# Linear attention and top-2 MoE: phase-one per-step instruction order rearranged on all four compute engines

A Trainium2 kernel in raw Bass, reviewed for correctness before it was run.

## The reference

~~~python
import numpy as np
import jax
import jax.numpy as jnp
def _softmax(x, axis=-1):
    return jax.nn.softmax(x, axis=axis)
def _gelu(x):
    return jax.nn.gelu(x, approximate=True)
def _silu(x):
    return jax.nn.silu(x)
def _sigmoid(x):
    return jax.nn.sigmoid(x)
def _layernorm(x, axis=-1, eps=1e-05):
    m = jnp.mean(x, axis=axis, keepdims=True)
    v = jnp.var(x, axis=axis, keepdims=True)
    return (x - m) / jnp.sqrt(v + eps)
def _scatter_add(tgt, idx, src, axis=0):
    return tgt.at[idx].add(src)
def _segment_sum(src, seg, n):
    return jax.ops.segment_sum(src, seg, n)
kernel_name = 'mk_seq_preln_d1_jaxref_r8_e18716'
def setup_inputs(seed: int=0):
    np.random.seed(seed)
    _w = jnp.asarray
    def _L0_attn_setup():
        import jax, jax.numpy as jnp
        import numpy as np
        B, N, E = (4, 512, 256)
        H_DIM = 256
        HEADS = 16
        DH = H_DIM // HEADS
        LN_EPS = 1e-05
        def _heads(t):
            b, n, _ = t.shape
            return t.reshape(b, n, HEADS, DH).transpose(0, 2, 1, 3)
        def _layernorm(x, g, b):
            mu = jnp.mean(x, axis=-1, keepdims=True)
            var = jnp.mean(jnp.square(x - mu), axis=-1, keepdims=True)
            return (x - mu) * jax.lax.rsqrt(var + LN_EPS) * g + b
        key = jax.random.key(seed)
        ks = jax.random.split(key, 10)
        s = 1.0 / np.sqrt(E)
        so = 1.0 / np.sqrt(H_DIM)
        return {'x': jax.random.normal(ks[0], (B, N, E), jnp.float32), 'Wqk': jax.random.normal(ks[1], (E, H_DIM), jnp.float32) * s, 'bqk': jnp.zeros((H_DIM,), jnp.float32), 'Wv': jax.random.normal(ks[2], (E, H_DIM), jnp.float32) * s, 'bv': jnp.zeros((H_DIM,), jnp.float32), 'Wu': jax.random.normal(ks[3], (E, H_DIM), jnp.float32) * s, 'bu': jnp.zeros((H_DIM,), jnp.float32), 'Wo': jax.random.normal(ks[4], (H_DIM, E), jnp.float32) * so, 'bo': jnp.zeros((E,), jnp.float32), 'ln_g': jnp.ones((H_DIM,), jnp.float32), 'ln_b': jnp.zeros((H_DIM,), jnp.float32)}
    _L0_attn_in = _L0_attn_setup()
    def _L0_ffn_setup():
        import jax, jax.numpy as jnp
        import numpy as np
        NUM_EXPERTS = 8
        TOP_K = 2
        EMB = 256
        MLP = 512
        B, S = (4, 128)
        key = jax.random.key(seed)
        ks = jax.random.split(key, 5)
        scale_x = 1.0
        return {'x': jax.random.normal(ks[0], (B, S, EMB), dtype=jnp.float32), 'gate_kernel': jax.random.normal(ks[1], (EMB, NUM_EXPERTS), dtype=jnp.float32) / np.sqrt(EMB), 'w0_kernel': jax.random.normal(ks[2], (NUM_EXPERTS, EMB, MLP), dtype=jnp.float32) / np.sqrt(EMB), 'w1_kernel': jax.random.normal(ks[3], (NUM_EXPERTS, EMB, MLP), dtype=jnp.float32) / np.sqrt(EMB), 'wo_kernel': jax.random.normal(ks[4], (NUM_EXPERTS, MLP, EMB), dtype=jnp.float32) / np.sqrt(MLP)}
    _L0_ffn_in = _L0_ffn_setup()
    _d = {'L0_attn_x': _L0_attn_in['x'], 'L0_attn_Wqk': _L0_attn_in['Wqk'], 'L0_attn_bqk': _L0_attn_in['bqk'], 'L0_attn_Wv': _L0_attn_in['Wv'], 'L0_attn_bv': _L0_attn_in['bv'], 'L0_attn_Wu': _L0_attn_in['Wu'], 'L0_attn_bu': _L0_attn_in['bu'], 'L0_attn_Wo': _L0_attn_in['Wo'], 'L0_attn_bo': _L0_attn_in['bo'], 'L0_attn_ln_g': _L0_attn_in['ln_g'], 'L0_attn_ln_b': _L0_attn_in['ln_b'], 'L0_ffn_gate_kernel': _L0_ffn_in['gate_kernel'], 'L0_ffn_w0_kernel': _L0_ffn_in['w0_kernel'], 'L0_ffn_w1_kernel': _L0_ffn_in['w1_kernel'], 'L0_ffn_wo_kernel': _L0_ffn_in['wo_kernel']}
    _x0 = _d['L0_attn_x']
    _d['L0_attn_x'] = jax.random.normal(jax.random.fold_in(jax.random.key(seed), 1), (4, 512, 256), dtype=_x0.dtype)
    del _x0
    return _d
def reference(L0_attn_x, L0_attn_Wqk, L0_attn_bqk, L0_attn_Wv, L0_attn_bv, L0_attn_Wu, L0_attn_bu, L0_attn_Wo, L0_attn_bo, L0_attn_ln_g, L0_attn_ln_b, L0_ffn_gate_kernel, L0_ffn_w0_kernel, L0_ffn_w1_kernel, L0_ffn_wo_kernel):
    def _L0_attn_ref(x, Wqk, bqk, Wv, bv, Wu, bu, Wo, bo, ln_g, ln_b):
        import jax, jax.numpy as jnp
        import numpy as np
        B, N, E = (4, 512, 256)
        H_DIM = 256
        HEADS = 16
        DH = H_DIM // HEADS
        LN_EPS = 1e-05
        def _heads(t):
            b, n, _ = t.shape
            return t.reshape(b, n, HEADS, DH).transpose(0, 2, 1, 3)
        def _layernorm(x, g, b):
            mu = jnp.mean(x, axis=-1, keepdims=True)
            var = jnp.mean(jnp.square(x - mu), axis=-1, keepdims=True)
            return (x - mu) * jax.lax.rsqrt(var + LN_EPS) * g + b
        q = x @ Wqk + bqk
        k = x @ Wqk + bqk
        v = jax.nn.silu(x @ Wv + bv)
        u = jax.nn.silu(x @ Wu + bu)
        q = jax.nn.elu(_heads(q))
        kh = jax.nn.elu(_heads(k))
        vh = _heads(v)
        kv = jnp.einsum('bhnd,bhne->bhde', kh, vh)
        out = jnp.einsum('bhnd,bhde->bhne', q, kv)
        out = out.transpose(0, 2, 1, 3).reshape(x.shape[0], x.shape[1], H_DIM)
        out = _layernorm(out, ln_g, ln_b)
        out = u * out
        return out @ Wo + bo
    def _L0_ffn_ref(x, gate_kernel, w0_kernel, w1_kernel, wo_kernel):
        import jax, jax.numpy as jnp
        import numpy as np
        NUM_EXPERTS = 8
        TOP_K = 2
        EMB = 256
        MLP = 512
        B, S = (4, 128)
        gate_logits = jnp.einsum('bsd,de->bse', x, gate_kernel)
        top_k_weights, top_k_indices = jax.lax.top_k(gate_logits, TOP_K)
        top_k_weights = jax.nn.softmax(top_k_weights.astype(jnp.float32), axis=-1).astype(x.dtype)
        one_hot = jax.nn.one_hot(top_k_indices, NUM_EXPERTS, dtype=x.dtype)
        combine = jnp.einsum('bsk,bske->bse', top_k_weights, one_hot)
        h0 = jnp.einsum('bsd,edm->bsem', x, w0_kernel)
        h1 = jnp.einsum('bsd,edm->bsem', x, w1_kernel)
        inter = jax.nn.silu(h0) * h1
        out = jnp.einsum('bse,bsem,emd->bsd', combine, inter, wo_kernel)
        return out
    x = L0_attn_x
    x = x + _L0_attn_ref(_layernorm(x, axis=-1), L0_attn_Wqk, L0_attn_bqk, L0_attn_Wv, L0_attn_bv, L0_attn_Wu, L0_attn_bu, L0_attn_Wo, L0_attn_bo, L0_attn_ln_g, L0_attn_ln_b)
    x = x + _L0_ffn_ref(_layernorm(x, axis=-1), L0_ffn_gate_kernel, L0_ffn_w0_kernel, L0_ffn_w1_kernel, L0_ffn_wo_kernel)
    return x
_drawn_inputs = setup_inputs
def setup_inputs(seed=0):
    import zlib
    import numpy as np
    out = dict(_drawn_inputs(seed))
    spreads = {'L0_attn_bqk': (0.0, 0.1),
     'L0_attn_bv': (0.0, 0.1),
     'L0_attn_bu': (0.0, 0.1),
     'L0_attn_bo': (0.0, 0.1),
     'L0_attn_ln_g': (1.0, 0.2),
     'L0_attn_ln_b': (0.0, 0.1)}
    factors = {}
    for name, (base, spread) in spreads.items():
        noise = np.random.default_rng([zlib.crc32(name.encode()), seed]).standard_normal(out[name].shape)
        drawn = base * np.exp(spread * noise) if base else spread * noise
        out[name] = jnp.asarray(drawn.astype(out[name].dtype))
    for name, factor in factors.items():
        out[name] = (out[name] * factor).astype(out[name].dtype)
    return out
~~~

## The kernel before

This version passed the check below.

Parts that the change does not touch are left out, as marked.

~~~python
import concourse.bass as bass
from concourse import mybir
from contextlib import ExitStack
def linear_attention_then_top2_moe(nc, x, Wqk, bqk, Wv, bv, Wu, bu, Wo, bo, ln_g, ln_b, gate, w0, w1, wo, out):
    f32, f16, bf16, i32 = mybir.dt.float32, mybir.dt.float16, mybir.dt.bfloat16, mybir.dt.int32
    ALU, ACT, AX = mybir.AluOpType, mybir.ActivationFunctionType, mybir.AxisListType
    P = 128
    T, E = x.shape
    EXPERTS, _, MLP = w0.shape
    TILES = T // P
    PER = 4
    GROUPS = TILES // PER
    DH = 16
    KT = E // P
    MT = MLP // P
    EPS = 1e-5
    TOP = 2
    REGION = T + P
    SPARE = EXPERTS * REGION
    BLOCKS = (TOP * T + EXPERTS * (P - 1)) // P
    XW, WW, IW = 256.0, 256.0, 64.0
    HI, LO, COMB, TOK, ROW = 0, E // 2, E, E + EXPERTS, E + 16
    CH = 1024
    NCH = 3
    EW = NCH * CH
    sent = nc.dram_tensor("sent", (SPARE + P, ROW), f32).ap()
    ctx = ExitStack()
    with ctx:
        def sb(name, shape, dt):
            return ctx.enter_context(nc.sbuf_tensor(name, shape, dt))
        def pb(name, shape, dt):
            return ctx.enter_context(nc.psum_tensor(name, shape, dt))
        def sem(name):
            return ctx.enter_context(nc.semaphore(name))
# ... lines 35 to 55 left out
        BC = 4 * E // P
# ... lines 57 to 76 left out
        QR = 8
# ... lines 78 to 127 left out
        SL = 4
# ... lines 129 to 249 left out
        CONST_STEPS = 19
# ... lines 251 to 257 left out
        GROUP = [(0, 4), (4, 4), (8, 4), (12, 2), (14, 2)]
        FIRST_STEP, STEPS = -1, TILES + 13
        NCHUNK = NCH * EXPERTS
        def live(i):
            return 0 <= i < TILES
        def chunks_of(i):
            each = [2] + [1] * 12 + [0] * 2 + [1] * 10
            assert sum(each) == NCHUNK
            return range(sum(each[:i + 1]), sum(each[:i + 2]))
        def stats_of(i):
            j = i - 5
            return [j] if 0 <= j < TILES - PER else list(range(j, TILES)) if j == TILES - PER else []
        def routed(i, lag):
            for n, (t0, nt) in enumerate(GROUP):
                if t0 + nt - 1 == i - lag:
# ... lines 273 to 277 left out
        def _(sp):
# ... lines 279 to 312 left out
            for n in range(QR):
                sp.wait_ge(s_sent[n], 16 * TOP * TILES // QR)
            def load(j, slot):
                off = sp.value_load(boff_i[0:1, bass.ds(j, 1)], min_val=0, max_val=SPARE)
# ... lines 317 to 328 left out
        def _(pool):
# ... lines 330 to 332 left out
            g.memset(before[:], 1.0).then_inc(s_const, 1)
            g.memset(headmask[:], 0.5).then_inc(s_const, 1)
            g.memset(neghalf[:], -0.5).then_inc(s_const, 1)
            pool.wait_ge(s_const, 5)
            g.affine_select(out=ident[:], in_=ident[:], compare_op=ALU.not_equal, fill=1.0, base=0,
                            pattern=[[-1, P]], channel_multiplier=1).then_inc(s_const, 1)
            g.affine_select(out=ident16[:], in_=ident16[:], compare_op=ALU.not_equal, fill=1.0, base=0,
                            pattern=[[-1, P]], channel_multiplier=1).then_inc(s_const, 1)
            g.affine_select(out=before[:], in_=before[:], compare_op=ALU.is_gt, fill=0.0, base=0,
                            pattern=[[1, P]], channel_multiplier=-1).then_inc(s_const, 1)
            hm = headmask[:].rearrange("p (k a c) -> p k a c", k=KT, c=DH)
            g.affine_select(out=hm, in_=hm, compare_op=ALU.is_ge, fill=0.0, base=0,
                            pattern=[[0, KT], [-DH, P // DH], [0, DH]], channel_multiplier=1).then_inc(s_const, 1)
            def ln1_scale(n):
                at_ = slice(PER * n, PER * n + PER)
                pool.wait_ge(s_ve1, n + 1)
                g.tensor_tensor(rs1[:, at_], ve1[:, at_], neghalf[:, 0:PER], ALU.pow).then_inc(s_rs1, 1)
                pool.wait_ge(s_rs1, 3 * n + 1)
                g.tensor_tensor(nm1[:, at_], mv1[:, at_, 0], rs1[:, at_], ALU.mult).then_inc(s_rs1, 1)
                pool.wait_ge(s_rs1, 3 * n + 2)
                g.tensor_scalar(nm1[:, at_], nm1[:, at_], -1.0, 1.0, ALU.mult, ALU.mult).then_inc(s_rs1, 1)
            ln1_scale(0)
            pool.wait_ge(s_const, 9)
            g.affine_select(out=hm, in_=hm, compare_op=ALU.is_ge, fill=0.0, base=DH - 1,
                            pattern=[[0, KT], [DH, P // DH], [0, DH]], channel_multiplier=-1).then_inc(s_const, 1)
            g.iota(desc[:], [[0, PER], [-1, EXPERTS]], base=EXPERTS, channel_multiplier=0,
                   allow_small_or_imprecise_dtypes=True).then_inc(s_const, 1)
            g.iota(region0[:], [[0, PER], [REGION, EXPERTS]], base=0, channel_multiplier=0,
                   allow_small_or_imprecise_dtypes=True).then_inc(s_const, 1)
            g.iota(thresholds[:], [[0, EXPERTS], [P, TILES]], base=0, channel_multiplier=0,
                   allow_small_or_imprecise_dtypes=True).then_inc(s_const, 1)
            g.iota(blockno[:], [[1, BLOCKS], [0, EXPERTS]], base=0, channel_multiplier=0,
                   allow_small_or_imprecise_dtypes=True).then_inc(s_const, 1)
            g.iota(block128[:], [[P, BLOCKS]], base=0, channel_multiplier=0,
                   allow_small_or_imprecise_dtypes=True).then_inc(s_const, 1)
            g.iota(tokno[:], [[P, TILES]], base=0, channel_multiplier=1).then_inc(s_const, 1)
            g.memset(padrows[:], 0.0).then_inc(s_const, 1)
            pool.wait_ge(s_const, 17)
            g.iota(padrows[:, TOK:TOK + 1].bitcast(i32), [[0, 1]], base=T, channel_multiplier=1).then_inc(s_const, 1)
            g.memset(rows[:, :, TOK + 1:ROW], 0.0).then_inc(s_const, 1)
            def send(i, c):
                for n, (t0, nt) in enumerate(GROUP):
                    per = 1 if t0 < 2 * PER else 2
                    first = per * (i - (t0 + nt + 11))
                    if 0 <= first < nt:
                        pool.wait_ge(s_slots, n + 1)
                        for k in range(first, first + per):
                            g.indirect_dma_start(sent, bass.IndirectOffsetOnAxis(slots_i[:, n % 3, c, k:k + 1], 0),
                                                 rows[:, (t0 + k) % QR, :], None).then_inc(s_sent[(t0 + k) % QR], 16)
            for i in range(0, STEPS):
                if 0 <= i < GROUPS - 1:
                    ln1_scale(i + 1)
                if live(i - 8):
                    n = (i - 8) % 2
                    pool.wait_ge(s_mv3, i - 7)
                    g.tensor_scalar(ve3[:, n:n + 1], mv3[:, n, 1:2], 1.0, EPS, ALU.mult, ALU.add).then_inc(s_ve3, 1)
                    pool.wait_ge(s_ve3, i - 7)
                    g.tensor_tensor(rs3[:, n:n + 1], ve3[:, n:n + 1], neghalf[:, 0:1], ALU.pow).then_inc(s_rs3, 1)
                send(i, 0)
                js = stats_of(i)
                if js:
                    w, n = slice(js[0] % QR, js[0] % QR + len(js)), len(js)
                    pool.wait_ge(s_mv2, js[-1] + 1)
                    g.tensor_scalar(ve2[:, w], mv2[:, w, 1], 1.0, EPS, ALU.mult, ALU.add).then_inc(s_ve2, n)
                    pool.wait_ge(s_ve2, js[-1] + 1)
                    g.tensor_tensor(rs2[:, w], ve2[:, w], neghalf[:, 0:n], ALU.pow).then_inc(s_rs2, n)
                    pool.wait_ge(s_rs2, js[-1] + 1)
                    if n == 1:
                        g.tensor_scalar(nm2[:, w], mv2[:, w, 0], rs2[:, w], -1.0, ALU.mult, ALU.mult).then_inc(s_nm2, 1)
                    else:
                        g.tensor_tensor(ve2[:, w], mv2[:, w, 0], rs2[:, w], ALU.mult).then_inc(s_ve2, n)
                        pool.wait_ge(s_ve2, js[-1] + 1 + n)
                        g.tensor_scalar(nm2[:, w], ve2[:, w], -1.0, 1.0, ALU.mult, ALU.mult).then_inc(s_nm2, n)
                send(i, 1)
            for n in range(PER):
                pool.wait_ge(s_store[n], 16 * TILES // PER)
            pool.wait_ge(s_spare, 32)
            def add_block(j, slot, head):
                pool.wait_ge(s_ys, j + 1)
                if not head:
                    pool.wait_ge(s_added, 16 * j)
                pool.nop(nofuse=True)
                g.indirect_dma_start(out, bass.IndirectOffsetOnAxis(blk[slot][:, TOK:TOK + 1].bitcast(i32), 0),
                                     ys[slot], None, compute_op=ALU.add).then_inc(s_added, 16)
            add_block(0, 0, True)
            with pool.Fori(0, (BLOCKS - 3) // SL) as k:
                for r in range(SL):
                    add_block(SL * k + 1 + r, (1 + r) % SL, False)
# ... lines 421 to 423 left out
        def _(act):
            a = nc.scalar
            for src, lo_ in ((Wqk, 0), (Wv, E), (Wu, 2 * E)):
                act.dma_start(wcat[:, :, lo_:lo_ + E], src.rearrange("(k p) n -> p k n", p=P)).then_inc(s_wA, 16)
            act.dma_start(wout[:], Wo.rearrange("(k p) n -> p k n", p=P)).then_inc(s_wB, 16)
            act.dma_start(gatew[:], gate.rearrange("(k p) n -> p k n", p=P)).then_inc(s_wB, 16)
            for k in range(KT):
                for dst, src in ((gamma, ln_g), (beta, ln_b)):
                    act.dma_start(dst[:, k:k + 1], src[k * P:(k + 1) * P].rearrange("(p a) -> p a", a=1)).then_inc(s_gb, 16)
            act.wait_ge(s_const, 5)
            a.activation(warm[:], neghalf[:, 0:1], ACT.Exp).then_inc(s_warm, 1)
            def chunk_high(n):
                act.wait_ge(s_stage[n % NCH], 16 * (n // NCH + 1))
                a.activation(w_hi[:, n // NCH, n % NCH * CH:n % NCH * CH + CH], stage[:, n % NCH, :], ACT.Copy,
                             scale=WW).then_inc(s_whi, 1)
            def normalise(i):
                if live(i - 6):
                    j = i - 6
                    act.wait_ge(s_nm2, j + 1)
                    a.activation(on[:, i % 2, :], pO[j], ACT.Identity, scale=rs2[:, j % QR:j % QR + 1],
                                 bias=nm2[:, j % QR:j % QR + 1]).then_inc(s_on, 1)
            def widen(i):
                if live(i - 6):
                    if i == 6:
                        act.wait_ge(s_gbh, 2)
                    else:
                        act.wait_ge(s_y, i - 6)
                    act.wait_ge(s_YT, i - 5)
                    for k in range(KT):
                        a.activation(onT[:, k * P:(k + 1) * P], pYT[:, k * P:(k + 1) * P], ACT.Identity,
                                     scale=gamma[:, k:k + 1], bias=beta[:, k:k + 1]).then_inc(s_onT, 1)
            for i in range(FIRST_STEP, STEPS):
                if i > TILES + 1:
                    normalise(i)
                if live(i - 9):
                    if i - 9 >= QR:
                        act.wait_ge(s_sent[(i - 9) % QR], 16 * TOP)
                    act.wait_ge(s_z, i - 8)
                    a.activation(rows[:, (i - 9) % QR, HI:HI + E // 2].bitcast(f16), z[:, (i - 9) % 2, :], ACT.Copy,
                                 scale=XW).then_inc(s_hi, 1)
                if live(i):
                    act.wait_ge(s_Q, i + 1)
                    a.activation(eq[:, i % 2, :], pQ[i % 2], ACT.Exp).then_inc(s_exp, 1)
                if i > TILES + 1:
                    widen(i)
                if live(i - 9):
                    act.wait_ge(s_ZT, i - 8)
                    a.activation(zT[:], pZT, ACT.Copy).then_inc(s_zT, 1)
                n = routed(i, 11)
                if n is not None:
                    act.wait_ge(s_dm, n + 1)
                    a.activation(ex[:, 0:GROUP[n][1]], dm[:, 0:GROUP[n][1]], ACT.Exp).then_inc(s_ex, 1)
                if live(i - 1):
                    act.wait_ge(s_QT, i)
                    a.activation(qT[:, (i - 1) % QR, :], pQT[(i - 1) % 2], ACT.Copy).then_inc(s_qT, 1)
                if i <= TILES + 1:
                    normalise(i)
                if live(i + 1):
                    act.wait_ge(s_rs1, 3 * ((i + 1) // PER + 1))
                    a.activation(xn[:, (i + 1) % 2, :], xall[:, i + 1, :], ACT.Identity, scale=rs1[:, i + 1:i + 2],
                                 bias=nm1[:, i + 1:i + 2]).then_inc(s_xn, 1)
                if i <= TILES + 1:
                    widen(i)
                if live(i):
                    act.wait_ge(s_VU, i + 1)
                    a.activation(th[:, i % 2, :], pVU[i % 2], ACT.Tanh, scale=0.5).then_inc(s_tanh, 1)
                if live(i + 1):
                    act.wait_ge(s_XT, i + 2)
                    a.activation(xT[:, (i + 1) % 2, :, :].rearrange("p k t -> p (k t)"), pXT[(i + 1) % 2], ACT.Copy)\
                     .then_inc(s_xT, 1)
                for n in chunks_of(i):
                    chunk_high(n)
            act.wait_ge(s_warm, 1)
            a.activation(warm[:], neghalf[:, 0:1], ACT.Silu).then_inc(s_warm, 1)
            act.wait_ge(s_padoff, 1)
            for e in range(EXPERTS // 2):
                off = act.value_load(padoff_i[0:1, e:e + 1], min_val=0, max_val=SPARE - P)
                act.dma_start(sent[bass.ds(off, P), :], padrows[:, :]).then_inc(s_padA, 16)
            def step(j, par):
                act.wait_ge(s_H0, j + 1)
                a.activation(sil[par], pH0[par], ACT.Silu, scale=1.0 / (XW * WW)).then_inc(s_sil, 1)
                act.wait_ge(s_IT, j + 1)
                a.activation(ih[par].rearrange("p k t -> p (k t)"), pIT, ACT.Copy).then_inc(s_ih, 1)
            step(0, 0)
            with act.Fori(0, (BLOCKS - 3) // SL) as k:
                for r in range(SL):
                    step(SL * k + 1 + r, (1 + r) % 2)
# ... lines 511 to 513 left out
        def _(dve):
            v = nc.vector
            def ln1_stats(grp):
# ... lines 517 to 522 left out
                dve.wait_ge(s_mv1, PER * grp + PER)
                v.tensor_scalar(ve1[:, PER * grp:PER * grp + PER], mv1[:, PER * grp:PER * grp + PER, 1], EPS, None,
                                ALU.add).then_inc(s_ve1, 1)
            ln1_stats(0)
            dve.wait_ge(s_brow, 64)
# ... lines 528 to 539 left out
            dve.wait_ge(s_gb, 16 * 2 * KT)
            v.tensor_scalar(gamma[:], gamma[:], 0.5, None, ALU.mult).then_inc(s_gbh, 1)
            v.tensor_scalar(beta[:], beta[:], 0.5, None, ALU.mult).then_inc(s_gbh, 1)
            dve.wait_ge(s_fill, 3)
            def chunk_low(n):
                dve.wait_ge(s_whi, n + 1)
                at_ = slice(n % NCH * CH, n % NCH * CH + CH)
                v.scalar_tensor_tensor(w_lo[:, n // NCH, at_], stage[:, n % NCH, :], WW, w_hi[:, n // NCH, at_],
                                       ALU.mult, ALU.subtract).then_inc(s_wlo, 1)
            chain = [0]
            def link(ins):
# ... lines 551 to 563 left out
            def route_second(n):
# ... lines 565 to 568 left out
                link(v.tensor_reduce(m1[:, w], lg2[:, w], AX.X, ALU.max))
                v.tensor_tensor(dm[:, w], m1[:, w], m0[:, w], ALU.subtract).then_inc(s_dm, 1)
                link(v.tensor_tensor(same[:, w], lg2[:, w], wide(m1[:, w], nt), ALU.is_equal))
                link(v.tensor_tensor(first[:, w], same[:, w], desc[:, w], ALU.mult))
                link(v.tensor_reduce(k0[:, w], first[:, w], AX.X, ALU.max))
                v.tensor_tensor(oh1[:, w], first[:, w], wide(k0[:, w], nt), ALU.is_equal).then_inc(s_oh, 1)
            def route_count(n):
                nt = GROUP[n][1]
                dve.wait_ge(s_oh, 2 * n + 2)
                v.tensor_tensor(chosen[:, n % 2, 0:nt], oh0[:, 0:nt], oh1[:, 0:nt], ALU.add).then_inc(s_chosen, 1)
                dve.wait_ge(s_chosen, n + 1)
                with nc.allow_low_precision("counts up to 16 are exact in bf16"):
                    link(v.tensor_reduce(inside[:], chosen[:, n % 2, 0:nt].rearrange("p t e -> p e t"), AX.X, ALU.add))
                v.tensor_tensor(sofar[:, 1 - n % 2], sofar[:, n % 2], inside[:], ALU.add).then_inc(s_sofar, 1)
            def route_weights(n):
                t0, nt = GROUP[n]
                w = slice(0, nt)
                r = slice(t0 % QR, t0 % QR + nt)
                dve.wait_ge(s_ex, n + 1)
                link(v.tensor_scalar(dm[:, w], ex[:, w], 1.0, None, ALU.add))
                link(v.reciprocal(p0[:, w], dm[:, w]))
# ... lines 590 to 594 left out
            def route_places(n):
                nt = GROUP[n][1]
                w = slice(0, nt)
                if n >= 3:
                    for t in range(GROUP[n - 3][0], sum(GROUP[n - 3])):
                        dve.wait_ge(s_sent[t % QR], 16 * TOP * (t // QR + 1))
                dve.wait_ge(s_meta, n + 1)
                dve.wait_ge(s_R, n + 1)
                v.tensor_tensor(place[:, w], pR[:, 0:nt * EXPERTS].rearrange("p (t e) -> p t e", e=EXPERTS),
                                region0[:, w], ALU.add).then_inc(s_place, 1)
                dve.wait_ge(s_place, n + 1)
                v.tensor_tensor(c0[:, w], place[:, w], oh0[:, w], ALU.mult)
                link(v.tensor_tensor(c1[:, w], place[:, w], oh1[:, w], ALU.mult))
                v.tensor_reduce(slots[:, 0, w], c0[:, w], AX.X, ALU.add)
                link(v.tensor_reduce(slots[:, 1, w], c1[:, w], AX.X, ALU.add))
                v.tensor_copy(slots_i[:, n % 3, :, w], slots[:, :, w]).then_inc(s_slots, 1)
            def take_stats(i):
                for j in stats_of(i):
                    dve.wait_ge(s_O, j + 1)
                    v.bn_stats(st2[:, j % QR, :], pO[j]).then_inc(s_st2, 1)
                for j in stats_of(i):
                    dve.wait_ge(s_st2, j + 1)
                    v.bn_aggr(mv2[:, j % QR, :], st2[:, j % QR, :]).then_inc(s_mv2, 1)
            for i in range(0, STEPS):
                best = routed(i, 10)
                places = routed(i, 11)
                if i == 1:
                    dve.wait_ge(s_const, CONST_STEPS)
                if live(i - 10):
                    dve.wait_ge(s_G, i - 9)
                    t0 = GROUP[group_of(i - 10)][0]
                    v.tensor_copy(lg[:, i - 10 - t0, :], pG).then_inc(s_lg, 1)
                if live(i - 8):
                    if i - 8 >= PER:
                        dve.wait_ge(s_store[(i - 8) % PER], 16 * ((i - 8) // PER))
                    dve.wait_ge(s_W, i - 7)
                    n = routed(i - 1, 11)
                    if n is not None:
                        dve.wait_ge(s_R, n + 1)
                    v.tensor_tensor(x2[:, (i - 8) % PER, :], pW, xall[:, i - 8, :], ALU.add).then_inc(s_x2, 1)
                if live(i - 8):
                    dve.wait_ge(s_x2, i - 7)
                    v.bn_stats(st3[:, i % 2, :], x2[:, (i - 8) % PER, :]).then_inc(s_st3, 1)
                if live(i - 9):
                    dve.wait_ge(s_hi, i - 8)
                    r = (i - 9) % QR
                    v.scalar_tensor_tensor(rows[:, r, LO:LO + E // 2].bitcast(f16), z[:, (i - 9) % 2, :], XW,
                                           rows[:, r, HI:HI + E // 2].bitcast(f16), ALU.mult, ALU.subtract).then_inc(s_lo, 1)
                if live(i - 8):
                    dve.wait_ge(s_st3, i - 7)
                    v.bn_aggr(mv3[:, i % 2, :], st3[:, i % 2, :]).then_inc(s_mv3, 1)
                if live(i):
                    dve.wait_ge(s_exp, i + 1)
                    v.tensor_scalar(eq[:, i % 2, :], eq[:, i % 2, :], 1.0, -1.0, ALU.min, ALU.add).then_inc(s_em1, 1)
                if live(i):
                    dve.wait_ge(s_em1, i + 1)
                    v.scalar_tensor_tensor(q[:, i % 2, :], pQ[i % 2], 0.0, eq[:, i % 2, :], ALU.max, ALU.add).then_inc(s_q, 1)
                if live(i - 6):
                    dve.wait_ge(s_onT, KT * (i - 5))
                    v.tensor_tensor(yT[:, i % 2, :], onT[:], uring[:, (i - 6) % 8, :], ALU.mult).then_inc(s_y, 1)
                if live(i - 8):
                    dve.wait_ge(s_rs3, i - 7)
                    v.tensor_scalar(z[:, i % 2, :], x2[:, (i - 8) % PER, :], mv3[:, i % 2, 0:1], rs3[:, i % 2:i % 2 + 1],
                                    ALU.subtract, ALU.mult).then_inc(s_z, 1)
                if i == TILES + 1:
                    take_stats(i)
                if best is not None:
                    dve.wait_ge(s_lg, i - 9)
                    route_best(best)
                if best is not None:
                    route_second(best)
                if best is not None:
                    route_count(best)
                if places is not None:
                    route_weights(places)
                for n in chunks_of(i - 1):
                    chunk_low(n)
                if places == len(GROUP) - 1:
                    dve.wait_ge(s_C, 1)
                    link(v.tensor_copy(count[:], pC))
                    v.tensor_tensor(padoff_i[:], count[:], region0[:, 0, :], ALU.add).then_inc(s_padoff, 1)
                if places is not None:
                    route_places(places)
                if 0 <= i < GROUPS - 1:
                    ln1_stats(i + 1)
                if i % PER == 0 and 0 < i <= TILES:
                    dve.wait_ge(s_KV, i)
                    v.tensor_tensor(kv[:, (i // PER - 1) % 2, :], pKV, headmask[:], ALU.mult).then_inc(s_kv, 1)
                if live(i):
                    dve.wait_ge(s_tanh, i + 1)
                    v.scalar_tensor_tensor(vv[:, i % 2, :], th[:, i % 2, 0:E], 1.0, pVU[i % 2][:, 0:E], ALU.add, ALU.mult)\
                     .then_inc(s_v, 1)
                    v.scalar_tensor_tensor(uring[:, i % 8, :], th[:, i % 2, E:2 * E], 1.0, pVU[i % 2][:, E:2 * E], ALU.add,
                                           ALU.mult).then_inc(s_u, 1)
                if i < TILES + 1:
                    take_stats(i)
            BE = [P, BLOCKS, EXPERTS]
            link(v.tensor_tensor(over, count[:].unsqueeze(2).to_broadcast([P, EXPERTS, TILES]), thresholds[:], ALU.is_gt))
            link(v.tensor_reduce(nblk[:], over, AX.X, ALU.add))
            link(v.tensor_tensor_scan(ends[:], oneE[:], nblk[:], 0.0, ALU.mult, ALU.add))
            link(v.tensor_tensor(past, ends[:].unsqueeze(1).to_broadcast(BE), blockno[:], ALU.is_le))
            link(v.tensor_reduce(bexp, past, AX.X, ALU.add))
            link(v.tensor_tensor(past2, past, nblk[:].unsqueeze(1).to_broadcast(BE), ALU.mult))
            link(v.tensor_reduce(bstart, past2, AX.X, ALU.add))
            link(v.scalar_tensor_tensor(boff, bstart, -float(P), block128[:], ALU.mult, ALU.add))
            link(v.scalar_tensor_tensor(boff, bexp, float(REGION), boff, ALU.mult, ALU.add))
            link(v.tensor_scalar(boff_i[:], boff, float(SPARE), None, ALU.min))
            link(v.tensor_scalar(bexp_i[:], bexp, float(EXPERTS - 1), None, ALU.min))
            dve.sem_inc(s_table, 1)
            def rows_turned(j, par):
                dve.wait_ge(s_XB, j + 1)
                v.tensor_copy(xb[par], pXB).then_inc(s_xb, 1)
            def step(j, slot, head, tail):
                par = slot % 2
                dve.wait_ge(s_sil, j + 1)
                dve.wait_ge(s_H1, j + 1)
                v.scalar_tensor_tensor(inter[par], pH1[par], IW / (XW * WW), sil[par], ALU.mult, ALU.mult)\
                 .then_inc(s_inter, 1)
                if not tail:
                    rows_turned(j + 1, 1 - par)
                if not head:
                    weigh(j - 1, (slot - 1) % SL)
                dve.wait_ge(s_ih, j + 1)
# ... lines 718 to 720 left out
            def weigh(j, slot):
                e = dve.value_load(bexp_i[0:1, bass.ds(j, 1)], min_val=0, max_val=EXPERTS - 1)
                dve.wait_ge(s_Y, j + 1)
                v.tensor_scalar(ys[slot], pY[slot % 2], blk[slot][:, bass.ds(COMB + e, 1)], 1.0 / (IW * WW),
                                ALU.mult, ALU.mult).then_inc(s_ys, 1)
            rows_turned(0, 0)
            step(0, 0, True, False)
            with dve.Fori(0, (BLOCKS - 3) // SL) as k:
                for r in range(SL):
                    step(SL * k + 1 + r, (1 + r) % SL, False, False)
            step(BLOCKS - 2, (BLOCKS - 2) % SL, False, False)
            step(BLOCKS - 1, (BLOCKS - 1) % SL, False, True)
            weigh(BLOCKS - 1, (BLOCKS - 1) % SL)
        @block.tensor
        def _(pe):
            m = nc.tensor
            pe.wait_ge(s_const, 7)
            def turn(dst, src, done):
                for k in range(KT):
                    mm = m.transpose(dst[:, k * P:(k + 1) * P], src[:, k * P:(k + 1) * P], ident[:])
                mm.then_inc(done, 1)
            def project(dst, lhs, w, c0_, n, done):
                m.matmul(dst, ones16[0:3, :], bias3[:, c0_:c0_ + n], start=True, stop=False)
                for k in range(KT):
                    mm = m.matmul(dst, lhs[:, k, :], w[:, k, :], start=False, stop=(k == KT - 1))
                mm.then_inc(done, 1)
            def turn_y(i):
                if live(i - 6):
                    pe.wait_ge(s_on, i - 5)
                    turn(pYT, on[:, i % 2, :], s_YT)
            for i in range(FIRST_STEP, STEPS):
                if live(i):
                    pe.wait_ge(s_xT, i + 1)
                    if i == 0:
                        pe.wait_ge(s_wA, 48)
                        pe.wait_ge(s_bias3, 48)
                        pe.wait_ge(s_fill, 1)
                    project(pQ[i % 2], xT[:, i % 2], wcat[:, :, 0:E], 0, E, s_Q)
                if i > TILES + 1:
                    turn_y(i)
                if live(i - 9):
                    pe.wait_ge(s_z, i - 8)
                    if live(i - 10):
                        pe.wait_ge(s_lg, i - 9)
                    turn(pZT, z[:, (i - 9) % 2, :], s_ZT)
                if live(i - 1):
                    pe.wait_ge(s_q, i)
                    turn(pQT[(i - 1) % 2], q[:, (i - 1) % 2, :], s_QT)
                if live(i):
                    if i >= 2:
                        pe.wait_ge(s_u, i - 1)
                    project(pVU[i % 2][:, 0:E], xT[:, i % 2], wcat[:, :, E:2 * E], E, E, s_V)
                if i <= TILES + 1:
                    turn_y(i)
                if live(i):
                    for c in range(KT):
                        dst = pVU[i % 2][:, E + c * P:E + (c + 1) * P]
                        c0_ = 2 * E + c * P
                        m.matmul(dst, bias3[:, c0_:c0_ + P], ones16[0:3, :], start=True, stop=False)
                        for k in range(KT):
                            mm = m.matmul(dst, wcat[:, k, c0_:c0_ + P], xT[:, i % 2, k, :], start=False, stop=(k == KT - 1))
                    mm.then_inc(s_VU, 1)
                if live(i + 1):
                    pe.wait_ge(s_xn, i + 2)
                    if live(i - 1):
                        pe.wait_ge(s_qT, i)
                    turn(pXT[(i + 1) % 2], xn[:, (i + 1) % 2, :], s_XT)
                if live(i - 1):
                    j = i - 1
                    pe.wait_ge(s_v, i)
                    if j % PER == 0 and j > 0:
                        pe.wait_ge(s_kv, j // PER)
                    for k in range(KT):
                        kc = slice(k * P, (k + 1) * P)
                        mm = m.matmul(pKV[:, kc], q[:, j % 2, kc], vv[:, j % 2, kc], start=(j % PER == 0 and k == 0),
                                      stop=(j % PER == PER - 1), skip_group_check=True)
                    mm.then_inc(s_KV, 1)
                for j in stats_of(i):
                    pe.wait_ge(s_kv, j // PER + 1)
                    pe.wait_ge(s_qT, j + 1)
                    if j >= TILES - PER:
                        pe.wait_ge(s_u, TILES)
                        pe.wait_ge(s_q, TILES)
                        pe.wait_ge(s_qT, TILES)
                    elif j >= 1:
                        pe.wait_ge(s_onT, KT * j)
                    for k in range(KT):
                        kc = slice(k * P, (k + 1) * P)
                        mm = m.matmul(pO[j][:, kc], qT[:, j % QR, kc], kv[:, j // PER % 2, kc], start=True, stop=True)
                    mm.then_inc(s_O, 1)
                if live(i - 7):
                    if i == 7:
                        pe.wait_ge(s_wB, 32)
                    pe.wait_ge(s_y, i - 6)
                    if live(i - 8):
                        pe.wait_ge(s_x2, i - 7)
                    n = routed(i - 1, 11)
                    if n is not None:
                        pe.wait_ge(s_place, n + 1)
                    project(pW, yT[:, (i - 7) % 2, :].rearrange("p (k t) -> p k t", t=P), wout, 3 * E, E, s_W)
                n = routed(i, 11)
                if n == 0:
                    pe.wait_ge(s_const, CONST_STEPS)
                if n is not None:
                    nt = GROUP[n][1]
                    pe.wait_ge(s_chosen, n + 1)
                    if n > 0:
                        pe.wait_ge(s_sofar, n)
                    if not live(i - 7):
                        pe.wait_ge(s_x2, TILES)
                    m.matmul(pR[:, 0:nt * EXPERTS], before[:], chosen[:, n % 2, 0:nt].rearrange("p t e -> p (t e)"),
                             start=True, stop=False)
                    for d in range(1, nt):
                        m.matmul(pR[:, d * EXPERTS:nt * EXPERTS], ones16[:],
                                 chosen[:, n % 2, 0:nt - d].rearrange("p t e -> p (t e)"), start=False, stop=False)
                    for t in range(nt):
                        mm = m.matmul(pR[:, t * EXPERTS:(t + 1) * EXPERTS], ones16[:], sofar[:, n % 2],
                                      start=False, stop=(t == nt - 1))
                    mm.then_inc(s_R, 1)
                if n == len(GROUP) - 1:
                    pe.wait_ge(s_sofar, n + 1)
                    m.matmul(pC, ones16[:], sofar[:, len(GROUP) % 2], start=True, stop=True).then_inc(s_C, 1)
                if live(i - 9):
                    pe.wait_ge(s_zT, i - 8)
                    for k in range(KT):
                        mm = m.matmul(pG, zT[:, k * P:(k + 1) * P], gatew[:, k, :], start=(k == 0), stop=(k == KT - 1))
                    mm.then_inc(s_G, 1)
            def turn_rows(j, slot, uses):
                pe.wait_ge(s_blk[slot], 16 * uses)
                r16 = blk[slot][:, 0:E].bitcast(f16)
                for k in range(2 * KT):
                    mm = m.transpose(pXB[:, k, :], r16[:, k * P:(k + 1) * P], ident16[:])
                mm.then_inc(s_XB, 1)
            def three(dst, pairs, done):
                last = len(pairs) * 3 - 1
                n = 0
                for hi, lo_, wh, wl in pairs:
                    for l, r in ((hi, wh), (hi, wl), (lo_, wh)):
                        mm = m.matmul(dst, l, r, start=(n == 0), stop=(n == last))
                        n += 1
                mm.then_inc(done, 1)
            def up(j, slot, e):
                par = slot % 2
# ... lines 864 to 868 left out
            def turn_inter(j, slot):
                par = slot % 2
                pe.wait_ge(s_inter, j + 1)
                for k in range(MT):
                    mm = m.transpose(pIT[:, k * P:(k + 1) * P], inter[par][:, k * P:(k + 1) * P], ident[:])
                mm.then_inc(s_IT, 1)
            def down(j, slot):
                par = slot % 2
# ... lines 877 to 898 left out
_INS = ['x', 'Wqk', 'bqk', 'Wv', 'bv', 'Wu', 'bu', 'Wo', 'bo', 'ln_g', 'ln_b']
_FFN = ['gate_kernel', 'w0_kernel', 'w1_kernel', 'wo_kernel']
def kernel(**inputs):
# ... lines 902 to 907 left out
    for name in ['L0_attn_' + n for n in _INS] + ['L0_ffn_' + n for n in _FFN]:
# ... lines 909 to 913 left out
        args.append(nc.dram_tensor("in_" + name, a.shape, _mybir.dt.from_np(a.dtype), kind="ExternalInput").ap())
    out = nc.dram_tensor("out_0", (batch * seq + 128, width), _mybir.dt.float32, kind="ExternalOutput").ap()
# ... lines 916 to 919 left out
~~~

## The change

The change re-times the software pipeline of the attention phase. The q·kv product of a step is issued after the output projection, and its layer-norm statistics, scale and normalisation follow one step later on VectorE, GpSimd and ScalarE. On TensorE and ScalarE the chain for the current tile (Q, Q transpose, V, U, tanh) now runs ahead of the older tiles' y and z transposes, and on VectorE the masked kv copy moves behind v and u. The last four tiles keep their batched handling at step `TILES + 1`, and the arithmetic is unchanged.

~~~diff
--- before.py
+++ after.py
@@ -378,32 +378,35 @@
                         pool.wait_ge(s_slots, n + 1)
                         for k in range(first, first + per):
                             g.indirect_dma_start(sent, bass.IndirectOffsetOnAxis(slots_i[:, n % 3, c, k:k + 1], 0),
                                                  rows[:, (t0 + k) % QR, :], None).then_inc(s_sent[(t0 + k) % QR], 16)
+            def scale(js):
+                w, n = slice(js[0] % QR, js[0] % QR + len(js)), len(js)
+                pool.wait_ge(s_mv2, js[-1] + 1)
+                g.tensor_scalar(ve2[:, w], mv2[:, w, 1], 1.0, EPS, ALU.mult, ALU.add).then_inc(s_ve2, n)
+                pool.wait_ge(s_ve2, js[-1] + 1)
+                g.tensor_tensor(rs2[:, w], ve2[:, w], neghalf[:, 0:n], ALU.pow).then_inc(s_rs2, n)
+                pool.wait_ge(s_rs2, js[-1] + 1)
+                if n == 1:
+                    g.tensor_scalar(nm2[:, w], mv2[:, w, 0], rs2[:, w], -1.0, ALU.mult, ALU.mult).then_inc(s_nm2, 1)
+                else:
+                    g.tensor_tensor(ve2[:, w], mv2[:, w, 0], rs2[:, w], ALU.mult).then_inc(s_ve2, n)
+                    pool.wait_ge(s_ve2, js[-1] + 1 + n)
+                    g.tensor_scalar(nm2[:, w], ve2[:, w], -1.0, 1.0, ALU.mult, ALU.mult).then_inc(s_nm2, n)
             for i in range(0, STEPS):
                 if 0 <= i < GROUPS - 1:
                     ln1_scale(i + 1)
+                if stats_of(i - 1) and i - 1 <= TILES:
+                    scale(stats_of(i - 1))
                 if live(i - 8):
                     n = (i - 8) % 2
                     pool.wait_ge(s_mv3, i - 7)
                     g.tensor_scalar(ve3[:, n:n + 1], mv3[:, n, 1:2], 1.0, EPS, ALU.mult, ALU.add).then_inc(s_ve3, 1)
                     pool.wait_ge(s_ve3, i - 7)
                     g.tensor_tensor(rs3[:, n:n + 1], ve3[:, n:n + 1], neghalf[:, 0:1], ALU.pow).then_inc(s_rs3, 1)
+                if i == TILES + 1:
+                    scale(stats_of(i))
                 send(i, 0)
-                js = stats_of(i)
-                if js:
-                    w, n = slice(js[0] % QR, js[0] % QR + len(js)), len(js)
-                    pool.wait_ge(s_mv2, js[-1] + 1)
-                    g.tensor_scalar(ve2[:, w], mv2[:, w, 1], 1.0, EPS, ALU.mult, ALU.add).then_inc(s_ve2, n)
-                    pool.wait_ge(s_ve2, js[-1] + 1)
-                    g.tensor_tensor(rs2[:, w], ve2[:, w], neghalf[:, 0:n], ALU.pow).then_inc(s_rs2, n)
-                    pool.wait_ge(s_rs2, js[-1] + 1)
-                    if n == 1:
-                        g.tensor_scalar(nm2[:, w], mv2[:, w, 0], rs2[:, w], -1.0, ALU.mult, ALU.mult).then_inc(s_nm2, 1)
-                    else:
-                        g.tensor_tensor(ve2[:, w], mv2[:, w, 0], rs2[:, w], ALU.mult).then_inc(s_ve2, n)
-                        pool.wait_ge(s_ve2, js[-1] + 1 + n)
-                        g.tensor_scalar(nm2[:, w], ve2[:, w], -1.0, 1.0, ALU.mult, ALU.mult).then_inc(s_nm2, n)
                 send(i, 1)
             for n in range(PER):
                 pool.wait_ge(s_store[n], 16 * TILES // PER)
             pool.wait_ge(s_spare, 32)
@@ -463,17 +466,8 @@
                                  scale=XW).then_inc(s_hi, 1)
                 if live(i):
                     act.wait_ge(s_Q, i + 1)
                     a.activation(eq[:, i % 2, :], pQ[i % 2], ACT.Exp).then_inc(s_exp, 1)
-                if i > TILES + 1:
-                    widen(i)
-                if live(i - 9):
-                    act.wait_ge(s_ZT, i - 8)
-                    a.activation(zT[:], pZT, ACT.Copy).then_inc(s_zT, 1)
-                n = routed(i, 11)
-                if n is not None:
-                    act.wait_ge(s_dm, n + 1)
-                    a.activation(ex[:, 0:GROUP[n][1]], dm[:, 0:GROUP[n][1]], ACT.Exp).then_inc(s_ex, 1)
                 if live(i - 1):
                     act.wait_ge(s_QT, i)
                     a.activation(qT[:, (i - 1) % QR, :], pQT[(i - 1) % 2], ACT.Copy).then_inc(s_qT, 1)
                 if i <= TILES + 1:
@@ -481,13 +475,19 @@
                 if live(i + 1):
                     act.wait_ge(s_rs1, 3 * ((i + 1) // PER + 1))
                     a.activation(xn[:, (i + 1) % 2, :], xall[:, i + 1, :], ACT.Identity, scale=rs1[:, i + 1:i + 2],
                                  bias=nm1[:, i + 1:i + 2]).then_inc(s_xn, 1)
-                if i <= TILES + 1:
-                    widen(i)
                 if live(i):
                     act.wait_ge(s_VU, i + 1)
                     a.activation(th[:, i % 2, :], pVU[i % 2], ACT.Tanh, scale=0.5).then_inc(s_tanh, 1)
+                widen(i)
+                if live(i - 9):
+                    act.wait_ge(s_ZT, i - 8)
+                    a.activation(zT[:], pZT, ACT.Copy).then_inc(s_zT, 1)
+                n = routed(i, 11)
+                if n is not None:
+                    act.wait_ge(s_dm, n + 1)
+                    a.activation(ex[:, 0:GROUP[n][1]], dm[:, 0:GROUP[n][1]], ACT.Exp).then_inc(s_ex, 1)
                 if live(i + 1):
                     act.wait_ge(s_XT, i + 2)
                     a.activation(xT[:, (i + 1) % 2, :, :].rearrange("p k t -> p (k t)"), pXT[(i + 1) % 2], ACT.Copy)\
                      .then_inc(s_xT, 1)
@@ -631,8 +631,10 @@
                     n = routed(i - 1, 11)
                     if n is not None:
                         dve.wait_ge(s_R, n + 1)
                     v.tensor_tensor(x2[:, (i - 8) % PER, :], pW, xall[:, i - 8, :], ALU.add).then_inc(s_x2, 1)
+                if i - 1 <= TILES:
+                    take_stats(i - 1)
                 if live(i - 8):
                     dve.wait_ge(s_x2, i - 7)
                     v.bn_stats(st3[:, i % 2, :], x2[:, (i - 8) % PER, :]).then_inc(s_st3, 1)
                 if live(i - 9):
@@ -676,19 +678,17 @@
                 if places is not None:
                     route_places(places)
                 if 0 <= i < GROUPS - 1:
                     ln1_stats(i + 1)
-                if i % PER == 0 and 0 < i <= TILES:
-                    dve.wait_ge(s_KV, i)
-                    v.tensor_tensor(kv[:, (i // PER - 1) % 2, :], pKV, headmask[:], ALU.mult).then_inc(s_kv, 1)
                 if live(i):
                     dve.wait_ge(s_tanh, i + 1)
                     v.scalar_tensor_tensor(vv[:, i % 2, :], th[:, i % 2, 0:E], 1.0, pVU[i % 2][:, 0:E], ALU.add, ALU.mult)\
                      .then_inc(s_v, 1)
                     v.scalar_tensor_tensor(uring[:, i % 8, :], th[:, i % 2, E:2 * E], 1.0, pVU[i % 2][:, E:2 * E], ALU.add,
                                            ALU.mult).then_inc(s_u, 1)
-                if i < TILES + 1:
-                    take_stats(i)
+                if i % PER == 0 and 0 < i <= TILES:
+                    dve.wait_ge(s_KV, i)
+                    v.tensor_tensor(kv[:, (i // PER - 1) % 2, :], pKV, headmask[:], ALU.mult).then_inc(s_kv, 1)
             BE = [P, BLOCKS, EXPERTS]
             link(v.tensor_tensor(over, count[:].unsqueeze(2).to_broadcast([P, EXPERTS, TILES]), thresholds[:], ALU.is_gt))
             link(v.tensor_reduce(nblk[:], over, AX.X, ALU.add))
             link(v.tensor_tensor_scan(ends[:], oneE[:], nblk[:], 0.0, ALU.mult, ALU.add))
@@ -747,40 +747,50 @@
             def turn_y(i):
                 if live(i - 6):
                     pe.wait_ge(s_on, i - 5)
                     turn(pYT, on[:, i % 2, :], s_YT)
+            def q_kv(i):
+                for j in stats_of(i):
+                    pe.wait_ge(s_kv, j // PER + 1)
+                    pe.wait_ge(s_qT, j + 1)
+                    if j >= TILES - PER:
+                        pe.wait_ge(s_u, TILES)
+                        pe.wait_ge(s_q, TILES)
+                        pe.wait_ge(s_qT, TILES)
+                    elif j >= 1:
+                        pe.wait_ge(s_onT, KT * j)
+                    for k in range(KT):
+                        kc = slice(k * P, (k + 1) * P)
+                        mm = m.matmul(pO[j][:, kc], qT[:, j % QR, kc], kv[:, j // PER % 2, kc], start=True, stop=True)
+                    mm.then_inc(s_O, 1)
             for i in range(FIRST_STEP, STEPS):
                 if live(i):
                     pe.wait_ge(s_xT, i + 1)
                     if i == 0:
                         pe.wait_ge(s_wA, 48)
                         pe.wait_ge(s_bias3, 48)
                         pe.wait_ge(s_fill, 1)
                     project(pQ[i % 2], xT[:, i % 2], wcat[:, :, 0:E], 0, E, s_Q)
-                if i > TILES + 1:
-                    turn_y(i)
-                if live(i - 9):
-                    pe.wait_ge(s_z, i - 8)
-                    if live(i - 10):
-                        pe.wait_ge(s_lg, i - 9)
-                    turn(pZT, z[:, (i - 9) % 2, :], s_ZT)
                 if live(i - 1):
                     pe.wait_ge(s_q, i)
                     turn(pQT[(i - 1) % 2], q[:, (i - 1) % 2, :], s_QT)
                 if live(i):
                     if i >= 2:
                         pe.wait_ge(s_u, i - 1)
                     project(pVU[i % 2][:, 0:E], xT[:, i % 2], wcat[:, :, E:2 * E], E, E, s_V)
-                if i <= TILES + 1:
-                    turn_y(i)
-                if live(i):
                     for c in range(KT):
                         dst = pVU[i % 2][:, E + c * P:E + (c + 1) * P]
                         c0_ = 2 * E + c * P
                         m.matmul(dst, bias3[:, c0_:c0_ + P], ones16[0:3, :], start=True, stop=False)
                         for k in range(KT):
                             mm = m.matmul(dst, wcat[:, k, c0_:c0_ + P], xT[:, i % 2, k, :], start=False, stop=(k == KT - 1))
                     mm.then_inc(s_VU, 1)
+                turn_y(i)
+                if live(i - 9):
+                    pe.wait_ge(s_z, i - 8)
+                    if live(i - 10):
+                        pe.wait_ge(s_lg, i - 9)
+                    turn(pZT, z[:, (i - 9) % 2, :], s_ZT)
                 if live(i + 1):
                     pe.wait_ge(s_xn, i + 2)
                     if live(i - 1):
                         pe.wait_ge(s_qT, i)
@@ -794,21 +804,10 @@
                         kc = slice(k * P, (k + 1) * P)
                         mm = m.matmul(pKV[:, kc], q[:, j % 2, kc], vv[:, j % 2, kc], start=(j % PER == 0 and k == 0),
                                       stop=(j % PER == PER - 1), skip_group_check=True)
                     mm.then_inc(s_KV, 1)
-                for j in stats_of(i):
-                    pe.wait_ge(s_kv, j // PER + 1)
-                    pe.wait_ge(s_qT, j + 1)
-                    if j >= TILES - PER:
-                        pe.wait_ge(s_u, TILES)
-                        pe.wait_ge(s_q, TILES)
-                        pe.wait_ge(s_qT, TILES)
-                    elif j >= 1:
-                        pe.wait_ge(s_onT, KT * j)
-                    for k in range(KT):
-                        kc = slice(k * P, (k + 1) * P)
-                        mm = m.matmul(pO[j][:, kc], qT[:, j % QR, kc], kv[:, j // PER % 2, kc], start=True, stop=True)
-                    mm.then_inc(s_O, 1)
+                if i == TILES + 1:
+                    q_kv(i)
                 if live(i - 7):
                     if i == 7:
                         pe.wait_ge(s_wB, 32)
                     pe.wait_ge(s_y, i - 6)
@@ -817,8 +816,10 @@
                     n = routed(i - 1, 11)
                     if n is not None:
                         pe.wait_ge(s_place, n + 1)
                     project(pW, yT[:, (i - 7) % 2, :].rearrange("p (k t) -> p k t", t=P), wout, 3 * E, E, s_W)
+                if i <= TILES:
+                    q_kv(i)
                 n = routed(i, 11)
                 if n == 0:
                     pe.wait_ge(s_const, CONST_STEPS)
                 if n is not None:
~~~

## The check

The check is the build for the chip, then a run in the instruction-level simulator with its race detector on. The run must end, and the outputs must be finite and agree with the reference within bounds. The ways it can end:

A. it passes
B. a data race: two accesses to the same memory (SBUF, PSUM or DRAM) that nothing orders, a PSUM bank conflict among them
C. a semaphore race: a wait that different increments can meet, or an increment or clear that is not ordered with a wait and can change what the wait sees
D. deadlock or hang: instructions wait on each other for ever, whether the build finds the cycle, the simulator stops, or the run times out
E. NaN or inf turns up in an output or on the way
F. wrong values: finite, but they differ from the reference by more than the check allows
G. a read of memory that was never written or still holds another tile's data, or an access out of bounds
H. the build refuses the kernel: no space, an operand or instruction that the hardware rules do not allow, or a check of the builder such as low-precision accumulation
I. the chip stops the program with an error

## The review, before the run

With the shapes given, TILES = 16, PER = 4, KT = 2, QR = 8 and STEPS = 29. `stats_of(i)` is [i-5] for i = 5..16 and [12..15] for i = 17. No instruction changes its operands, so the risk is order: deadlock, PSUM bank sharing and reuse of buffers.

**Statistics chain.**
- For i <= 16, TensorE issues `q_kv(i)` in step i.
- VectorE runs `take_stats(i - 1)` in steps 6..17. GpSimd runs `scale(stats_of(i - 1))` under the matching condition `i - 1 <= TILES`.
- ScalarE's `normalise(i)` needs `s_nm2 >= i-5`, which is tile i-6, exactly what GpSimd gives in step i.
- Step 17 handles tile 11 first, then 12..15. `s_ve2` runs 12, 16, 20 against waits for 12, 16 and 20.
- `s_mv2`, `s_rs2` and `s_nm2` all end at 16. No tile is done twice or missed.

**Deadlock, inside step i.**
- - From TensorE, VectorE's `lg`, `x2` and statistics need only step i-1.
- GpSimd's scale follows, then `normalise(i)`, then `xn`.
- TensorE's `turn_y(i)` needs `s_on`. `pZT` needs `s_z >= i-8` (VectorE step i-1) and `s_lg >= i-9` (the first VectorE instruction of step i).
- ScalarE's `tanh(i)` needs `s_VU`, now issued before `turn_y`. `widen(i)` then needs `s_YT`, and VectorE's `yT` needs `s_onT`.
- `q_kv(i)` waits for `s_onT` at KT*j, which is `widen(i)`. Nothing earlier in TensorE's step depends on `q_kv(i)`.
- - Step 14: `route_places(0)` needs `pR`, behind `q_kv(14)`. That needs `s_kv` 3 (step 12) and `s_onT` 18 (`widen(14)`), so it is reachable.
- Step 17: `take_stats(17)` needs `s_O` 16. `q_kv(17)` needs `s_kv` 4, which VectorE gives in step 16 after `s_KV` 16. It is reachable.
- `rows` slot 0 is reused in ScalarE step 17 and needs both sends of tile 0, made in GpSimd step 15. GpSimd's step-17 sends, now after the batch, are first needed by ScalarE step 19.

**kv after v and u.** The copy waits for `s_KV >= i`, from TensorE step i, where the KV matmul's own wait is `s_v >= i`. The next group's first matmul waits for `s_kv`. The overwritten kv slot was last read by `q_kv` four steps earlier, before that KV matmul in TensorE order.

**PSUM banks.** The allocation is not shown, so this deserves the least trust.
- The waits suggest `pO[0..11]` with `pYT`, `pZT` with `pG`, `pW` with `pR`, and `pQ`, `pQT` and `pXT` by parity. The last four `pO` appear to use the VU and Q banks.
- `pO`/`pYT`: `turn_y` waits for `s_on`, which implies the statistics read is over. `pO[j]` waits for `s_onT`, so the `pYT` read is over.
- `turn_y` before `pZT` is new for i <= 17. The passing version already used that order at i = 18..21 with no wait for `widen`, so the two do not share a bank.
- `pO` cannot share with `pW` or `pG`, because the old code read `pO` on VectorE while TensorE was free to write both.
- `pQT` and `pVU` now precede the `s_lg` wait. `pVU` fills its bank with 512 fp32 columns. `pQ` already ran before that wait, so `pG` is not in its bank.

**SBUF reuse.**
- `zT`: `s_ZT` comes after the previous `pG` in TensorE order.
- `onT`: `widen` waits for `s_y`.
- `yT`: VectorE's `x2` waited for `s_W` of the same slot.
- `th`: V waits for `s_u >= i-1` before `s_VU`.
- `qT`, `mv2`, `rs2`, `nm2`: eight slots, with the previous use closed by the onT chain.
- - `uring`: read six tiles after the write, by the same engine, whose wait for `s_onT` is behind TensorE's wait for `s_u`. The slot's next write is behind the wait for `s_W`, which follows `s_y`.

**Other checks.** Each moved semaphore still has one producing engine. For i > 17 each engine's order is as before, so the hand-over to the expert phase is unchanged. Operands, dtypes, start flags and initialisation are as before. Numerics are identical.

Chances: A 0.89, B 0.05, C 0.01, D 0.03, E 0.003, F 0.01, G 0.003, H 0.003, I 0.001.
Forecast: A

## The result

The version passed the check.

## Which parts matter

Each of these was run through the same check:

- the change without its part at lines 391 to 486 (from `send(i, 0)`) of the kernel before: failed with a data race ("RaceCondition: Single-core race (core 0) / READ(ve2) without proper synchronization with prior op WRITE(ve2) which is Pool instruction #40, but this READ is only synchronized with Pool instructions through #38. / Prior Instruction I-481 :  PL TensorScalarPtr wait:S[s_mv2]>=1 out=[dt.float32@ve2_set:[[8, 128], [1, 1]]] in=[dt.float32@mv2_set+1:[[16, 128], [2, 1]], 1, 0.00001] op0=AluOpType.mult reverse0=False op1=AluOpType.add reverse1=False apply_transpose=False is_tensor_scalar_addr=False is_scalar_tensor_tensor=False is_tensor_tensor_scan=False negate_")
- the change without its part at lines 783 to 821 (from `if live(i + 1):`) of the kernel before: deadlocked ("DeadlockException: Deadlock detected! / simulate(): machine quiescent with 75 timeline(s) still parked — deadlock: /   core 0 I-1461: parked on SemWait { wait: SyncWait { sync_type: semaphore, id: 146, ant_name: Some("s_onT"), wait_mode: sem_ge_imm, wait_value: Some(2), wait_reg: None }, receive_overhead_ns: 7 }")

## Why

The change moves instructions without altering an operand. Among the things to check are that each move is complete, that each wait still counts the right producer, that no engine waits on something queued behind it, and that reuse of buffers and banks stays ordered.

**Statistics chain.** `stats_of(i)` gives tile i-5 for i = 5 to 16 and tiles 12 to 15 at i = 17.
- VectorE runs `take_stats(i - 1)` under `if i - 1 <= TILES:`, and GpSimd runs `scale(stats_of(i - 1))` under the same bound. Step 17 is covered by `if i == TILES + 1:`.
- Step 6 therefore handles tile 0, which `normalise(6)` needs through `act.wait_ge(s_nm2, j + 1)`.
- In step 17 tile 11 is scaled first, then the batch. `s_ve2` goes 12, 16, 20 against waits of 12, 16 and 20.

The waits in `scale` are absolute counts, so they are sound only if each tile is scaled once. The first run with a part left out shows this. It failed with a race on `ve2`, at the write that waits `S[s_mv2]>=1`, which is tile 0.

Keeping the old inline block beside `scale` explains it. Tile 0 is scaled inline at i = 5 and again through `scale` at i = 6. The second `pow` waits for `s_ve2 >= 1`, which the first write already met, so nothing orders it after the second write. The message fits: the read is ordered only through Pool #38, and the second write is #40. Dropping the `i - 1 <= TILES` bound on GpSimd would rescale the batch at i = 18 in the same way (not run).

**The y chain on TensorE and ScalarE.** In a step up to i = 16 TensorE's order is `turn_y(i)`, then `project(pW, ...)`, then `q_kv(i)`. ScalarE's `widen(i)` waits for `s_YT` and raises `s_onT`. VectorE's `yT` waits for `s_onT`, and so does `q_kv` through `pe.wait_ge(s_onT, KT * j)`. Because `turn_y` precedes `q_kv` in TensorE's order, the chain can move. Placing `q_kv(i)` ahead of `turn_y(i)` would close a cycle at i = 6 to 16 (not run).

The second left-out run deadlocked on `s_onT` with `wait_value: Some(2)`. If the part starts with the lines inserted before `if live(i + 1):`, it takes the only remaining call of `turn_y` with it. Then `s_YT` never rises, `widen(6)` stays at its wait, and both waits for 2 on `s_onT` stay unmet. Those are VectorE's at i = 6 and TensorE's at i = 6 with j = 1. Which of the two I-1461 is, the message does not say.

**kv after v and u.** The copy waits for `s_KV >= i`, which comes from TensorE's step i. That matmul's own wait is `s_v >= i`, produced by VectorE one step earlier, and the waits ahead of it in TensorE's step need nothing that VectorE issues after the copy. The next group's first matmul waits through `pe.wait_ge(s_kv, j // PER)`. Without that wait it could overwrite `pKV` before the copy had read it (not run).

**PSUM.** The allocation is left out. `pYT` and `pZT` cannot share a bank: the passing version already issued `turn_y` and then the `pZT` transpose at i = 18 to 21 with no wait for `widen`. In the steps that write both (i = 7 to 17), `pW` and that step's `pO` are separate too, since the old order wrote `pW` right after `pO` without waiting for its statistics.

**Not settled.** Both left-out runs cut moves in half, so they show that the parts belong together. They do not test the finer order choices, such as `tanh` before `widen` or `kv` after `u`. No time for either version is shown.

## On a chip

The PSUM page says that two engines on one bank and quadrant at the same time raise an error and can return wrong data, so a chip run relies on the same semaphores and on an allocation that is left out above. The ScalarE page says each activation table is built only to an error budget, so the agreement with the reference should be measured again there. Nothing shown measures whether the new order is faster.

## The review in hindsight

The forecast was right, and two steps carried it. One was the count over the statistics chain, ending with "No tile is done twice or missed". The first left-out run shows what happens when that fails: the `ve2` race on tile 0.

The other was following `s_on`, `s_YT`, `widen`, `s_onT` and `q_kv` along TensorE's order, with "Nothing earlier in TensorE's step depends on `q_kv(i)`". The second left-out run stopped on a wait for `s_onT` in that chain.

The bank argument about `pYT` and `pZT` was also sound. It used an order that the passing version already had at i = 18 to 21, instead of guessing at the hidden allocation. Other statements in the PSUM part, such as `pO` sharing with `pYT`, are inferences from the waits, and the review marked that area as the least certain.

One small gap: the review listed counts for `scale` but did not say why they matter. The waits are absolute, so a repeated call would be let through by its own earlier increment.

## What to carry to other kernels

When work moves to another step, prove that the old and new call sites together cover each index exactly once. With absolute semaphore counts a duplicate can pass its own wait early, which the race detector reported here as a race, while a lost producer can show as a deadlock at a wait further downstream. For hidden PSUM banks, an order of two different engines' accesses on the same quadrants that an earlier version already used, with no wait and no chain of other waits between the two accesses, is evidence that the two tensors do not share a bank, if that version passed a check that reports bank conflicts.
